# Normalised cross-attention with skip path, then LoRA-merged feed-forward layer

A Trainium2 kernel in raw Bass, and a series of changes to it. Each change is traced through the code, then its result is given.

The first block walks the batches in four column steps each: the tensor engine transposes the probabilities and forms energies, skip products and attention products as three fp16 high/low passes, while the scalar, vector and gpsimd engines normalise `x`, take the softmax and add the skip and attention parts into `xbuf`. The second block adds the LoRA product to each of the 16 weight tiles and splits the sum into fp16 halves in `W`. The third block normalises each row of `x1`, transposes it through `tbank`, splits it into `yT`, multiplies it by `W` in `mbank` and adds product and bias to `xt`. The eight PSUM banks are reused by all three blocks. Orders between engines come from semaphore counts that completing instructions raise and other engines await; the loops are written with `Fori`, with the last iteration peeled in the first and third blocks.

## The inputs

The reference program's inputs, by name, type and shape:

~~~text
x: float32 [16, 256, 2048]
ctx_1024: float32 [16, 256, 512]
L0_xattn_Wq: float32 [256, 256]
L0_xattn_Wk: float32 [256, 256]
L0_xattn_Wv: float32 [256, 256]
L0_xattn_Wskip: float32 [256, 256]
L0_ffn_lora_A: float32 [8, 16, 2048]
L0_ffn_lora_B: float32 [8, 2048, 16]
L0_ffn_W: float32 [2048, 2048]
L0_ffn_bias: float32 [2048]
L0_ffn_lora_weights: float32 [8]
~~~

## The kernel

This version passes the check below.

~~~python
from collections import namedtuple
from contextlib import ExitStack
import concourse.bass as bass
from concourse import mybir
P = 128
NC = 512
EPS = 1e-5
LORA_SCALE = 2.0
XS = 2.0 ** 10
PS = 2.0 ** 14
TOP = 2.0 ** 14
TINY = 2.0 ** -100
ALU = mybir.AluOpType
ACT = mybir.ActivationFunctionType
AX_X = mybir.AxisListType.X
F16 = mybir.dt.float16
F32 = mybir.dt.float32
U32 = mybir.dt.uint32
ABSMAX = bass.bass_isa.ReduceOp.absmax
EXPONENT = 0x7F800000
Step = namedtuple("Step", "g b h p j")
def xattn_ffn(nc, x, ctx_, wq, wk, wvT, wskipT, lora_a, lora_bT, lora_w, wT, bias, x1, out):
    B, C, N = x.shape
    M = ctx_.shape[2]
    R = lora_a.shape[0]
    CT, MT, KT, OC = C // P, M // P, N // P, N // NC
    STEPS = N // NC
    NT = NC // P
    ROWS = B * C // P
    assert CT == 2 and M == NC and R == P and STEPS == 4 and B % 2 == 0 and ROWS % 2 == 0
    def step(b, h, p, j):
        return Step(STEPS * b + j, b, h, p, j)
    def after(s, n=1):
        for _ in range(n):
            if s.j < STEPS - 1:
                s = Step(s.g + 1, s.b, s.h, s.p, s.j + 1)
            else:
                s = Step(s.g + 1, s.b + 1, s.h + s.p, 1 - s.p, 0)
        return s
    def batches(eng, body):
        with eng.Fori(0, B // 2 - 1) as i:
            for p in range(2):
                for j in range(STEPS):
                    body(step(2 * i + p, i, p, j), 2)
        for p in range(2):
            for j in range(STEPS):
                body(step(B - 2 + p, B // 2 - 1, p, j), 1 - p)
    with ExitStack() as stack:
        def sb(name, shape, dt, where=None):
            return (where or stack).enter_context(nc.sbuf_tensor(name, shape, dt))
        def sem(name):
            return stack.enter_context(nc.semaphore(name))
        bank = [stack.enter_context(nc.psum_tensor(f"bank{i}", [P, NC], F32)) for i in range(8)]
        W = sb("W", [P, KT, 2, N], F16)
        def spare(k0, k1):
            return W[:, k0:k1].rearrange("p k s n -> p (k s n)").bitcast(F32)
        xbuf = [spare(KT - 4 + 2 * p, KT - 2 + 2 * p).rearrange("p (t n) -> p t n", t=CT) for p in range(2)]
        raw = spare(KT - 5, KT - 4).rearrange("p (v n) -> p v n", v=2)
        ident = sb("ident", [P, P], F32)
        lora_b_sb = sb("lora_b_sb", [P, N], F32)
        coef = sb("coef", [P, 1], F32)
        carrier = sb("carrier", [P, 1], F32)
        wmax = sb("wmax", [P, KT], F32)
        with ExitStack() as a:
            qk_w = sb("qk_w", [P, 2, CT, C], F32, a)
            mT = sb("mT", [P, CT, C], F32, a)
            wv_sb = sb("wv_sb", [P, CT, C], F32, a)
            wsk_raw = sb("wsk_raw", [P, CT, C], F32, a)
            wsk = sb("wsk", [P, 2, CT, C], F16, a)
            ctx_sb = sb("ctx_sb", [P, CT, M], F32, a)
            xn32 = sb("xn32", [P, CT, NC], F32, a)
            xn = sb("xn", [P, 2, 2, CT, NC], F16, a)
            kk = sb("kk", [P, 2, 2, CT, M], F16, a)
            vT = sb("vT", [P, 2, 2, MT, C], F16, a)
            prob = sb("prob", [P, NT, M], F32, a)
            pT = sb("pT", [P, 2, MT, NC], F16, a)
            skip32 = sb("skip32", [P, CT, NC], F32, a)
            stats = sb("stats", [P, CT, STEPS, 6], F32, a)
            mv = sb("mv", [P, 2, CT, 2], F32, a)
            veps = sb("veps", [P, CT], F32, a)
            half = sb("half", [P, CT], F32, a)
            rstd = sb("rstd", [P, 2, CT], F32, a)
            amax = sb("amax", [P, 2], F32, a)
            gmax = sb("gmax", [P, 2], F32, a)
            cmax = sb("cmax", [P, 2], F32, a)
            pow2 = sb("pow2", [P, 2], F32, a)
            unscale = sb("unscale", [P, 2], F32, a)
            kvscale = sb("kvscale", [P, 2], F32, a)
            escale = sb("escale", [P, 2], F32, a)
            vscale = sb("vscale", [P, 2], F32, a)
            wsk_sc = sb("wsk_sc", [P, 8], F32, a)
            rowmax = sb("rowmax", [P, NT], F32, a)
            nmax = sb("nmax", [P, NT], F32, a)
            rsum = sb("rsum", [P, NT], F32, a)
            rinv = sb("rinv", [P, NT], F32, a)
            KV_STEPS = 6
            ebank, sbank, abank = bank[0:4], bank[4:6], bank[6:8]
            w_in = sem("w_in")
            wv_in = sem("wv_in")
            lora_in = sem("lora_in")
            x_in = [[sem(f"x_in{p}{j}") for j in range(STEPS)] for p in range(2)]
            ctx_in = sem("ctx_in")
            x1_out = sem("x1_out")
            ident_zero, ident_ok = sem("ident_zero"), sem("ident_ok")
            half_ok, lora_b_ok = sem("half_ok"), sem("lora_b_ok")
            mT_done, mT_ok = sem("mT_done"), sem("mT_ok")
            wsk_max, wsk_all, wsk_step = sem("wsk_max"), sem("wsk_all"), sem("wsk_step")
            wsk_hi, wsk_lo = sem("wsk_hi"), sem("wsk_lo")
            bn_done, mv_done, veps_done = sem("bn_done"), sem("mv_done"), sem("veps_done")
            rstd_done = sem("rstd_done")
            kk_done, v_done = sem("kk_done"), sem("v_done")
            kk_raw, v_raw = sem("kk_raw"), sem("v_raw")
            kv_max, kv_all, kv_step = sem("kv_max"), sem("kv_all"), sem("kv_step")
            kv_hi, kv_lo = sem("kv_hi"), sem("kv_lo")
            xn_done, xn_hi, xn_lo = sem("xn_done"), sem("xn_hi"), sem("xn_lo")
            skip_done, skip_out, x1a = sem("skip_done"), sem("skip_out"), sem("x1a")
            att_done, x1b = sem("att_done"), sem("x1b")
            e_done, max_done, nmax_done = sem("e_done"), sem("max_done"), sem("nmax_done")
            exp_done, rinv_done, prob_done = sem("exp_done"), sem("rinv_done"), sem("prob_done")
            t_done, pT_hi, pT_lo = sem("t_done"), sem("pT_hi"), sem("pT_lo")
            x_v = x.rearrange("b (t p) n -> b p t n", p=P)
            x1_v = x1.rearrange("b (t p) n -> b p t n", p=P)
            ctx_v = ctx_.rearrange("b (t p) m -> b p t m", p=P)
            block = a.enter_context(nc.Block())
            @block.sync
            def _(sp):
                for b in range(2):
                    for j in range(STEPS):
                        cols = slice(j * NC, (j + 1) * NC)
                        sp.dma_start(xbuf[b][:, :, cols], x_v[b][:, :, cols]).then_inc(x_in[b][j], 16)
                sp.wait_ge(v_done, 1)
                sp.dma_start(ctx_sb[:], ctx_v[1]).then_inc(ctx_in, 16)
                def body(s, ahead):
                    cols = slice(s.j * NC, (s.j + 1) * NC)
                    sp.wait_ge(x1b, CT * (s.g + 1))
                    sp.dma_start(x1_v[s.b][:, :, cols], xbuf[s.p][:, :, cols]).then_inc(x1_out, 16)
                    sp.wait_ge(x1_out, 16 * (s.g + 1))
                    if ahead == 2:
                        sp.dma_start(xbuf[s.p][:, :, cols], x_v[s.b + 2][:, :, cols]).then_inc(x_in[s.p][s.j], 16)
                        if s.j == 0:
                            sp.wait_ge(v_done, s.b + 2)
                            sp.dma_start(ctx_sb[:], ctx_v[s.b + 2]).then_inc(ctx_in, 16)
                batches(sp, body)
            @block.scalar
            def _(act):
                act.dma_start(ctx_sb[:], ctx_v[0]).then_inc(ctx_in, 16)
                act.dma_start(qk_w[:, 0], wq.rearrange("(t p) c -> p t c", p=P)).then_inc(w_in, 16)
                act.dma_start(qk_w[:, 1], wk.rearrange("(t p) c -> p t c", p=P)).then_inc(w_in, 16)
                act.dma_start(wv_sb[:], wvT.rearrange("(t p) c -> p t c", p=P)).then_inc(wv_in, 16)
                act.dma_start(wsk_raw[:], wskipT.rearrange("(t p) c -> p t c", p=P)).then_inc(wv_in, 16)
                act.dma_start(lora_b_sb[:], lora_bT).then_inc(lora_in, 16)
                act.dma_start(coef[:], lora_w).then_inc(lora_in, 16)
                act.wait_ge(mT_done, CT)
                for t in range(CT):
                    last = act.activation(mT[:, t, :], sbank[t][:, 0:C], ACT.Copy)
                last.then_inc(mT_ok, 1)
                def keys_values_raw(b):
                    act.wait_ge(kk_done, b + 1)
                    for t in range(CT):
                        last = act.activation(raw[:, 0, t * M:(t + 1) * M], sbank[t][:, :], ACT.Copy)
                    last.then_inc(kk_raw, 1)
                    act.wait_ge(v_done, b + 1)
                    for t in range(2):
                        last = act.activation(raw[:, 1, t * NC:(t + 1) * NC], abank[t][:, :], ACT.Copy)
                    last.then_inc(v_raw, 1)
                def keys_values_hi(b, p):
                    act.wait_ge(kv_step, KV_STEPS * b + 4)
                    for v, dst in enumerate((kk, vT)):
                        act.activation(dst[:, p, 0].rearrange("p t n -> p (t n)"), raw[:, v, :], ACT.Copy,
                                       scale=kvscale[:, v:v + 1]).then_inc(kv_hi, 1)
                def exponentials(s):
                    for t in range(NT):
                        act.wait_ge(nmax_done, NT * s.g + t + 1)
                        act.activation(prob[:, t, :], ebank[t][:, :], ACT.Exp, bias=nmax[:, t:t + 1],
                                       scale=escale[:, s.p:s.p + 1], accum_out=rsum[:, t:t + 1]).then_inc(exp_done, 1)
                def xn_hi_of(s):
                    for t in range(CT):
                        act.wait_ge(xn_done, CT * s.g + t + 1)
                        act.activation(xn[:, s.j % 2, 0, t, :], xn32[:, t, :], ACT.Copy).then_inc(xn_hi, 1)
                first = step(0, 0, 0, 0)
                xn_hi_of(first)
                act.wait_ge(wsk_step, 4)
                act.activation(wsk[:, 0].rearrange("p t c -> p (t c)"), wsk_raw[:].rearrange("p t c -> p (t c)"),
                               ACT.Copy, scale=wsk_sc[:, 5:6]).then_inc(wsk_hi, 1)
                xn_hi_of(after(first))
                keys_values_raw(0)
                keys_values_hi(0, 0)
                exponentials(first)
                def body(s, ahead):
                    for t in range(NT):
                        act.wait_ge(t_done, NT * s.g + t + 1)
                        act.activation(pT[:, 0, :, t * P:(t + 1) * P],
                                       ebank[t][:, :].rearrange("p (m n) -> p m n", m=MT), ACT.Copy).then_inc(pT_hi, 1)
                    act.wait_ge(pT_lo, NT * s.g + 1)
                    for t in range(CT):
                        act.wait_ge(skip_done, CT * s.g + t + 1)
                        act.activation(skip32[:, t, :], sbank[t][:, :], ACT.Copy,
                                       scale=wsk_sc[:, 6:7]).then_inc(skip_out, 1)
                    last = ahead == 0
                    if not (last and s.j == 3):
                        exponentials(after(s))
                    if not (last and s.j >= 2):
                        xn_hi_of(after(s, 2))
                    if ahead and s.j == 0:
                        keys_values_raw(s.b + 1)
                    if ahead and s.j == 2:
                        keys_values_hi(s.b + 1, 1 - s.p)
                batches(act, body)
            @block.gpsimd
            def _(pool):
                pool.memset(ident[:], 0.0).then_inc(ident_zero, 1)
                pool.wait_ge(ident_zero, 1)
                pool.affine_select(out=ident[:], in_=ident[:], compare_op=ALU.not_equal, fill=1.0, base=0,
                                   pattern=[[-1, P]], channel_multiplier=1).then_inc(ident_ok, 1)
                pool.memset(half[:], -0.5).then_inc(half_ok, 1)
                pool.wait_ge(half_ok, 1)
                def inverse_deviation(b, p):
                    pool.wait_ge(veps_done, b + 1)
                    pool.tensor_tensor(rstd[:, p, :], veps[:], half[:], ALU.pow).then_inc(rstd_done, 1)
                def keys_values_max():
                    pool.partition_all_reduce(gmax[:], amax[:], P, ABSMAX).then_inc(kv_all, 1)
                def normalised_lo(s):
                    for t in range(CT):
                        pool.wait_ge(xn_hi, CT * s.g + t + 1)
                        pool.tensor_tensor(xn[:, s.j % 2, 1, t, :], xn32[:, t, :], xn[:, s.j % 2, 0, t, :],
                                           ALU.subtract).then_inc(xn_lo, 1)
                first = step(0, 0, 0, 0)
                inverse_deviation(0, 0)
                normalised_lo(first)
                pool.wait_ge(wsk_max, 1)
                pool.partition_all_reduce(wsk_sc[:, 1:2], wsk_sc[:, 0:1], P, ABSMAX).then_inc(wsk_all, 1)
                normalised_lo(after(first))
                pool.wait_ge(kv_max, 2)
                keys_values_max()
                def body(s, ahead):
                    last = ahead == 0
                    cols = slice(s.j * NC, (s.j + 1) * NC)
                    for t in range(CT):
                        pool.wait_ge(skip_out, CT * s.g + t + 1)
                        pool.tensor_tensor(xbuf[s.p][:, t, cols], xbuf[s.p][:, t, cols], skip32[:, t, :],
                                           ALU.add).then_inc(x1a, 1)
                    if not (last and s.j >= 2):
                        normalised_lo(after(s, 2))
                    if ahead and s.j == 1:
                        pool.wait_ge(kv_max, 2 * (s.b + 2))
                        inverse_deviation(s.b + 1, 1 - s.p)
                        keys_values_max()
                batches(pool, body)
            @block.vector
            def _(dve):
                def chunk_stats(b, h, p, j):
                    dve.wait_ge(x_in[p][j], 16 * (h + 1))
                    for t in range(CT):
                        dve.bn_stats(stats[:, t, j, :], xbuf[p][:, t, j * NC:(j + 1) * NC]).then_inc(bn_done, 1)
                def batch_stats(b, p):
                    dve.wait_ge(bn_done, CT * STEPS * (b + 1))
                    dve.memset(carrier[:], 0.0)
                    for t in range(CT):
                        dve.bn_aggr(mv[:, p, t, :], stats[:, t].rearrange("p j s -> p (j s)")).then_inc(mv_done, 1)
                    dve.wait_ge(mv_done, CT * (b + 1))
                    dve.tensor_scalar(veps[:], mv[:, p, :, 1], EPS, XS ** -2, ALU.add, ALU.mult).then_inc(veps_done, 1)
                def normalise(s):
                    dve.wait_ge(rstd_done, s.b + 1)
                    dve.wait_ge(xn_lo, CT * s.g)
                    for t in range(CT):
                        dve.tensor_scalar(xn32[:, t, :], xbuf[s.p][:, t, s.j * NC:(s.j + 1) * NC],
                                          mv[:, s.p, t, 0:1], rstd[:, s.p, t:t + 1],
                                          ALU.subtract, ALU.mult).then_inc(xn_done, 1)
                def keys_values_amax(b):
                    for v, ready in enumerate((kk_raw, v_raw)):
                        dve.wait_ge(ready, b + 1)
                        dve.tensor_reduce(amax[:, v:v + 1], raw[:, v, :], AX_X, ALU.max,
                                          apply_absolute_value=True).then_inc(kv_max, 1)
                def keys_values_scales(b, p):
                    k = KV_STEPS * b
                    dve.wait_ge(kv_all, b + 1)
                    dve.tensor_scalar(cmax[:], gmax[:], TINY, None, ALU.max).then_inc(kv_step, 1)
                    dve.wait_ge(kv_step, k + 1)
                    dve.tensor_scalar(pow2[:].bitcast(U32), cmax[:].bitcast(U32), EXPONENT, None,
                                      ALU.bitwise_and).then_inc(kv_step, 1)
                    dve.wait_ge(kv_step, k + 2)
                    dve.tensor_scalar(unscale[:], pow2[:], 1.0 / TOP, None, ALU.mult).then_inc(kv_step, 1)
                    dve.wait_ge(kv_step, k + 3)
                    dve.reciprocal(kvscale[:], unscale[:]).then_inc(kv_step, 1)
                    dve.tensor_scalar(escale[:, p:p + 1], unscale[:, 0:1], 1.0 / (XS * C ** 0.5), None,
                                      ALU.mult).then_inc(kv_step, 1)
                    dve.tensor_scalar(vscale[:, p:p + 1], unscale[:, 1:2], 1.0 / PS, None,
                                      ALU.mult).then_inc(kv_step, 1)
                    dve.wait_ge(kv_step, k + KV_STEPS)
                def keys_values_lo(b, p):
                    for v, dst in enumerate((kk, vT)):
                        dve.wait_ge(kv_hi, 2 * b + v + 1)
                        hi, lo = (dst[:, p, q].rearrange("p t n -> p (t n)") for q in range(2))
                        dve.scalar_tensor_tensor(out=lo, in0=raw[:, v, :], scalar=kvscale[:, v:v + 1], in1=hi,
                                                 op0=ALU.mult, op1=ALU.subtract).then_inc(kv_lo, 1)
                def negated_max(s, t):
                    dve.wait_ge(e_done, NT * s.g + t + 1)
                    dve.tensor_reduce(rowmax[:, t:t + 1], ebank[t][:, :], AX_X, ALU.max).then_inc(max_done, 1)
                    dve.wait_ge(max_done, NT * s.g + t + 1)
                    dve.tensor_scalar(nmax[:, t:t + 1], rowmax[:, t:t + 1], escale[:, s.p:s.p + 1], -1.0,
                                      ALU.mult, ALU.mult).then_inc(nmax_done, 1)
                def probabilities(s, t):
                    dve.wait_ge(exp_done, NT * s.g + t + 1)
                    dve.reciprocal(rinv[:, t:t + 1], rsum[:, t:t + 1]).then_inc(rinv_done, 1)
                    dve.wait_ge(rinv_done, NT * s.g + t + 1)
                    dve.tensor_scalar(prob[:, t, :], prob[:, t, :], rinv[:, t:t + 1], PS,
                                      ALU.mult, ALU.mult).then_inc(prob_done, 1)
                def softmax(s):
                    negated_max(s, 0)
                    negated_max(s, 1)
                    for t in range(NT):
                        if t + 2 < NT:
                            negated_max(s, t + 2)
                        probabilities(s, t)
                for j in range(STEPS):
                    chunk_stats(0, 0, 0, j)
                batch_stats(0, 0)
                first = step(0, 0, 0, 0)
                normalise(first)
                dve.wait_ge(wv_in, 32)
                dve.tensor_reduce(wsk_sc[:, 0:1], wsk_raw[:].rearrange("p t c -> p (t c)"), AX_X, ALU.max,
                                  apply_absolute_value=True).then_inc(wsk_max, 1)
                dve.wait_ge(wsk_all, 1)
                dve.tensor_scalar(wsk_sc[:, 2:3], wsk_sc[:, 1:2], TINY, None, ALU.max).then_inc(wsk_step, 1)
                dve.wait_ge(wsk_step, 1)
                dve.tensor_scalar(wsk_sc[:, 3:4].bitcast(U32), wsk_sc[:, 2:3].bitcast(U32), EXPONENT, None,
                                  ALU.bitwise_and).then_inc(wsk_step, 1)
                dve.wait_ge(wsk_step, 2)
                dve.tensor_scalar(wsk_sc[:, 4:5], wsk_sc[:, 3:4], 1.0 / TOP, None, ALU.mult).then_inc(wsk_step, 1)
                dve.wait_ge(wsk_step, 3)
                dve.tensor_scalar(wsk_sc[:, 6:7], wsk_sc[:, 4:5], 1.0 / XS, None, ALU.mult).then_inc(wsk_lo, 1)
                dve.reciprocal(wsk_sc[:, 5:6], wsk_sc[:, 4:5]).then_inc(wsk_step, 1)
                normalise(after(first))
                dve.wait_ge(wsk_hi, 1)
                dve.scalar_tensor_tensor(out=wsk[:, 1].rearrange("p t c -> p (t c)"),
                                         in0=wsk_raw[:].rearrange("p t c -> p (t c)"), scalar=wsk_sc[:, 5:6],
                                         in1=wsk[:, 0].rearrange("p t c -> p (t c)"),
                                         op0=ALU.mult, op1=ALU.subtract).then_inc(wsk_lo, 1)
                keys_values_amax(0)
                keys_values_scales(0, 0)
                keys_values_lo(0, 0)
                dve.wait_ge(lora_in, 32)
                dve.tensor_scalar(lora_b_sb[:], lora_b_sb[:], coef[:, 0:1], LORA_SCALE,
                                  ALU.mult, ALU.mult).then_inc(lora_b_ok, 1)
                softmax(first)
                def body(s, ahead):
                    last = ahead == 0
                    cols = slice(s.j * NC, (s.j + 1) * NC)
                    for t in range(NT):
                        dve.wait_ge(pT_hi, NT * s.g + t + 1)
                        dve.tensor_tensor(pT[:, 1, :, t * P:(t + 1) * P],
                                          ebank[t][:, :].rearrange("p (m n) -> p m n", m=MT),
                                          pT[:, 0, :, t * P:(t + 1) * P], ALU.subtract).then_inc(pT_lo, 1)
                    if ahead and s.j == 3:
                        keys_values_lo(s.b + 1, 1 - s.p)
                    if not (last and s.j >= 2):
                        dve.wait_ge(skip_done, CT * (s.g + 1))
                        normalise(after(s, 2))
                    if not (last and s.j == 3):
                        softmax(after(s))
                    if ahead and s.j < 2:
                        for j in (2 * s.j, 2 * s.j + 1):
                            chunk_stats(s.b + 1, s.h + s.p, 1 - s.p, j)
                    if ahead and s.j == 1:
                        batch_stats(s.b + 1, 1 - s.p)
                        keys_values_amax(s.b + 1)
                    for t in range(CT):
                        dve.wait_ge(att_done, CT * s.g + t + 1)
                        dve.wait_ge(x1a, CT * s.g + t + 1)
                        dve.scalar_tensor_tensor(out=xbuf[s.p][:, t, cols], in0=abank[t][:, :],
                                                 scalar=vscale[:, s.p:s.p + 1], in1=xbuf[s.p][:, t, cols],
                                                 op0=ALU.mult, op1=ALU.add).then_inc(x1b, 1)
                    if ahead and s.j == 1:
                        keys_values_scales(s.b + 1, 1 - s.p)
                batches(dve, body)
            @block.tensor
            def _(pe):
                def three_passes(dst, lhs, rhs, k, n):
                    pe.matmul(dst, lhs[0], rhs[0], start=(k == 0), stop=False)
                    pe.matmul(dst, lhs[0], rhs[1], start=False, stop=False)
                    return pe.matmul(dst, lhs[1], rhs[0], start=False, stop=(k == n - 1))
                def keys(b):
                    pe.wait_ge(ctx_in, 16 * (b + 1))
                    for t in range(CT):
                        for k in range(CT):
                            mm = pe.matmul(sbank[t][:, :], mT[:, k, t * P:(t + 1) * P], ctx_sb[:, k, :],
                                           start=(k == 0), stop=(k == CT - 1))
                    mm.then_inc(kk_done, 1)
                def values(b):
                    for m in range(MT):
                        for k in range(CT):
                            mm = pe.matmul(abank[m // 2][:, (m % 2) * C:(m % 2 + 1) * C],
                                           ctx_sb[:, k, m * P:(m + 1) * P], wv_sb[:, k, :],
                                           start=(k == 0), stop=(k == CT - 1))
                    mm.then_inc(v_done, 1)
                def energies(s, first=False):
                    pe.wait_ge(xn_lo, CT * (s.g + 1))
                    pe.wait_ge(kv_lo, 2 * s.b + 1)
                    for t in range(NT):
                        if not first:
                            pe.wait_ge(pT_lo, NT * (s.g - 1) + t + 1)
                        for k in range(CT):
                            mm = three_passes(ebank[t][:, :],
                                              [xn[:, s.j % 2, q, k, t * P:(t + 1) * P] for q in range(2)],
                                              [kk[:, s.p, q, k, :] for q in range(2)], k, CT)
                        mm.then_inc(e_done, 1)
                pe.wait_ge(w_in, 32)
                for t in range(CT):
                    for k in range(CT):
                        mm = pe.matmul(sbank[t][:, 0:C], qk_w[:, 1, k, t * P:(t + 1) * P], qk_w[:, 0, k, :],
                                       start=(k == 0), stop=(k == CT - 1))
                    mm.then_inc(mT_done, 1)
                pe.wait_ge(mT_ok, 1)
                pe.wait_ge(wv_in, 32)
                keys(0)
                values(0)
                first = step(0, 0, 0, 0)
                energies(first, True)
                pe.wait_ge(ident_ok, 1)
                pe.wait_ge(wsk_lo, 2)
                def body(s, ahead):
                    for t in range(NT):
                        pe.wait_ge(prob_done, NT * s.g + t + 1)
                        for m in range(MT):
                            mm = pe.transpose(ebank[t][:, m * P:(m + 1) * P], prob[:, t, m * P:(m + 1) * P], ident[:])
                        mm.then_inc(t_done, 1)
                    if s.j == 1:
                        pe.wait_ge(kk_raw, s.b + 1 + (ahead > 0))
                    for t in range(CT):
                        for k in range(CT):
                            mm = three_passes(sbank[t][:, :],
                                              [wsk[:, q, k, t * P:(t + 1) * P] for q in range(2)],
                                              [xn[:, s.j % 2, q, k, :] for q in range(2)], k, CT)
                        mm.then_inc(skip_done, 1)
                    if ahead or s.j < 3:
                        energies(after(s))
                    pe.wait_ge(pT_lo, NT * (s.g + 1))
                    pe.wait_ge(kv_lo, 2 * s.b + 2)
                    if s.j == 1:
                        pe.wait_ge(v_raw, s.b + 1 + (ahead > 0))
                    for t in range(CT):
                        for m in range(MT):
                            mm = three_passes(abank[t][:, :],
                                              [vT[:, s.p, q, m, t * P:(t + 1) * P] for q in range(2)],
                                              [pT[:, q, m, :] for q in range(2)], m, MT)
                        mm.then_inc(att_done, 1)
                    if ahead and s.j == 0:
                        pe.wait_ge(skip_out, CT * (s.g + 1))
                        keys(s.b + 1)
                        pe.wait_ge(x1b, CT * (s.g + 1))
                        values(s.b + 1)
                batches(pe, body)
        with ExitStack() as w:
            stage = sb("stage", [P, 2, N], F32, w)
            lora_a_sb = sb("lora_a_sb", [P, 2, P], F32, w)
            wrow = sb("wrow", [P, 2, 4], F32, w)
            stage_in = [sem(f"stage_in{u}") for u in range(2)]
            lora_done, lora_added = sem("lora_done"), sem("lora_added")
            wrow_step, w_hi, w_lo = sem("wrow_step"), sem("w_hi"), sem("w_lo")
            W_STEPS = 5
            block = w.enter_context(nc.Block())
            def tiles(eng, body):
                with eng.Fori(0, KT // 2) as i:
                    for u in range(2):
                        body(2 * i + u, i, u)
            @block.sync
            def _(sp):
                def load(kt, u):
                    sp.dma_start(stage[:, u, :], wT[kt]).then_inc(stage_in[u], 16)
                    sp.dma_start(lora_a_sb[:, u, :], lora_a[:, bass.ts(kt, P)]).then_inc(stage_in[u], 16)
                load(0, 0)
                load(1, 1)
                with sp.Fori(0, KT // 2 - 1) as i:
                    for u in range(2):
                        sp.wait_ge(w_lo, 2 * i + u + 1)
                        load(2 * i + u + 2, u)
            @block.tensor
            def _(pe):
                pe.wait_ge(skip_out, CT * STEPS * B)
                pe.wait_ge(x1b, CT * STEPS * B)
                def body(kt, i, u):
                    pe.wait_ge(stage_in[u], 32 * (i + 1))
                    for o in range(OC):
                        pe.matmul(bank[4 * u + o][:, :], lora_a_sb[:, u, :], lora_b_sb[:, o * NC:(o + 1) * NC],
                                  start=True, stop=True).then_inc(lora_done, 1)
                tiles(pe, body)
            @block.vector
            def _(dve):
                def body(kt, i, u):
                    dve.wait_ge(stage_in[u], 32 * (i + 1))
                    for o in range(OC):
                        dve.wait_ge(lora_done, OC * kt + o + 1)
                        cols = slice(o * NC, (o + 1) * NC)
                        dve.tensor_tensor(stage[:, u, cols], bank[4 * u + o][:, :], stage[:, u, cols],
                                          ALU.add).then_inc(lora_added, 1)
                    k = W_STEPS * kt
                    dve.wait_ge(lora_added, OC * (kt + 1))
                    dve.tensor_reduce(wrow[:, u, 0:1], stage[:, u, :], AX_X, ALU.max,
                                      apply_absolute_value=True).then_inc(wrow_step, 1)
                    dve.wait_ge(wrow_step, k + 1)
                    dve.tensor_scalar(wrow[:, u, 1:2], wrow[:, u, 0:1], TINY, None, ALU.max).then_inc(wrow_step, 1)
                    dve.wait_ge(wrow_step, k + 2)
                    dve.tensor_scalar(wmax[:, bass.ds(kt, 1)].bitcast(U32), wrow[:, u, 1:2].bitcast(U32), EXPONENT,
                                      None, ALU.bitwise_and).then_inc(wrow_step, 1)
                    dve.wait_ge(wrow_step, k + 3)
                    dve.tensor_scalar(wrow[:, u, 2:3], wmax[:, bass.ds(kt, 1)], 1.0 / TOP, None,
                                      ALU.mult).then_inc(wrow_step, 1)
                    dve.wait_ge(wrow_step, k + 4)
                    dve.reciprocal(wrow[:, u, 3:4], wrow[:, u, 2:3]).then_inc(wrow_step, 1)
                    dve.wait_ge(w_hi, kt + 1)
                    dve.scalar_tensor_tensor(out=W[:, bass.ds(kt, 1), 1, :].rearrange("p k n -> p (k n)"),
                                             in0=stage[:, u, :], scalar=wrow[:, u, 3:4],
                                             in1=W[:, bass.ds(kt, 1), 0, :].rearrange("p k n -> p (k n)"),
                                             op0=ALU.mult, op1=ALU.subtract).then_inc(w_lo, 1)
                tiles(dve, body)
            @block.scalar
            def _(act):
                def body(kt, i, u):
                    act.wait_ge(wrow_step, W_STEPS * (kt + 1))
                    act.activation(W[:, bass.ds(kt, 1), 0, :].rearrange("p k n -> p (k n)"), stage[:, u, :],
                                   ACT.Copy, scale=wrow[:, u, 3:4]).then_inc(w_hi, 1)
                tiles(act, body)
        with ExitStack() as f:
            xt = sb("xt", [P, 2, N], F32, f)
            yn = sb("yn", [P, N], F32, f)
            yT = sb("yT", [P, 2, 2, KT, P], F16, f)
            bias_sb = sb("bias_sb", [P, N], F32, f)
            stats = sb("stats2", [P, OC, 6], F32, f)
            mv = sb("mv2", [P, 2], F32, f)
            veps = sb("veps2", [P, 1], F32, f)
            half = sb("half2", [P, 1], F32, f)
            rstd = sb("rstd2", [P, 1], F32, f)
            fold = sb("fold", [P, KT], F32, f)
            top = sb("top", [P, 4], F32, f)
            mbank, tbank = bank[0:4], bank[4:8]
            xt_in = [sem(f"xt_in{u}") for u in range(2)]
            bias_in = sem("bias_in")
            out_done = sem("out_done")
            half_ok, top_max, top_all, top_step = (sem(n) for n in ("half2_ok", "top_max", "top_all", "top_step"))
            fold_ok = sem("fold_ok")
            bn_done, mv_done, veps_done, rstd_done = (sem(n) for n in ("bn2", "mv2_done", "veps2_done", "rstd2_done"))
            yn_done, biased = sem("yn_done"), sem("biased")
            t_done, y_hi, y_lo = sem("t2_done"), sem("y_hi"), sem("y_lo")
            mm_done, result = sem("mm_done"), sem("result")
            x1_r = x1.rearrange("b (t p) n -> (b t) p n", p=P)
            out_r = out.rearrange("b (t p) n -> (b t) p n", p=P)
            HALF = N // 2
            block = f.enter_context(nc.Block())
            def rows(eng, body):
                with eng.Fori(0, ROWS // 2 - 1) as i:
                    for u in range(2):
                        body(2 * i + u, i, u, 2)
                for u in range(2):
                    body(ROWS - 2 + u, ROWS // 2 - 1, u, 1 - u)
            @block.sync
            def _(sp):
                sp.wait_ge(w_lo, KT)
                sp.dma_start(xt[:, 0, :], x1_r[0]).then_inc(xt_in[0], 16)
                sp.dma_start(xt[:, 1, :], x1_r[1]).then_inc(xt_in[1], 16)
                sp.dma_start(bias_sb[:], bias.partition_broadcast(P)).then_inc(bias_in, 16)
                def body(r, i, u, ahead):
                    for q in range(2):
                        sp.wait_ge(result, OC * r + 2 * (q + 1))
                        sp.dma_start(out_r[r][:, q * HALF:(q + 1) * HALF],
                                     xt[:, u, q * HALF:(q + 1) * HALF]).then_inc(out_done, 16)
                    sp.wait_ge(out_done, 32 * (r + 1))
                    if ahead == 2:
                        sp.dma_start(xt[:, u, :], x1_r[r + 2]).then_inc(xt_in[u], 16)
                rows(sp, body)
            @block.gpsimd
            def _(pool):
                pool.wait_ge(w_lo, KT)
                pool.memset(half[:], -0.5).then_inc(half_ok, 1)
                pool.wait_ge(half_ok, 1)
                pool.wait_ge(top_max, 1)
                pool.partition_all_reduce(top[:, 1:2], top[:, 0:1], P, ABSMAX).then_inc(top_all, 1)
                def prepare(r):
                    pool.wait_ge(veps_done, r + 1)
                    pool.tensor_tensor(rstd[:], veps[:], half[:], ALU.pow).then_inc(rstd_done, 1)
                def add_bias(r, u):
                    pool.wait_ge(yn_done, r + 1)
                    pool.tensor_tensor(xt[:, u, :], xt[:, u, :], bias_sb[:], ALU.add).then_inc(biased, 1)
                prepare(0)
                pool.wait_ge(bias_in, 16)
                add_bias(0, 0)
                def body(r, i, u, ahead):
                    if ahead:
                        prepare(r + 1)
                        add_bias(r + 1, 1 - u)
                rows(pool, body)
            @block.vector
            def _(dve):
                dve.tensor_reduce(top[:, 0:1], wmax[:], AX_X, ALU.max).then_inc(top_max, 1)
                dve.wait_ge(top_all, 1)
                dve.reciprocal(top[:, 2:3], top[:, 1:2]).then_inc(top_step, 1)
                dve.tensor_scalar(top[:, 3:4], top[:, 1:2], 1.0 / (TOP * XS), None, ALU.mult).then_inc(top_step, 1)
                dve.wait_ge(top_step, 2)
                dve.tensor_scalar(fold[:], wmax[:], top[:, 2:3], None, ALU.mult).then_inc(fold_ok, 1)
                def normalise(r, i, u):
                    dve.wait_ge(xt_in[u], 16 * (i + 1))
                    for o in range(OC):
                        dve.bn_stats(stats[:, o, :], xt[:, u, o * NC:(o + 1) * NC]).then_inc(bn_done, 1)
                    dve.wait_ge(bn_done, OC * (r + 1))
                    dve.memset(carrier[:], 0.0)
                    dve.bn_aggr(mv[:], stats[:].rearrange("p o s -> p (o s)")).then_inc(mv_done, 1)
                    dve.wait_ge(mv_done, r + 1)
                    dve.tensor_scalar(veps[:], mv[:, 1:2], EPS, XS ** -2, ALU.add, ALU.mult).then_inc(veps_done, 1)
                    dve.wait_ge(rstd_done, r + 1)
                    if not (isinstance(r, int) and r == 0):
                        dve.wait_ge(t_done, 4 * r)
                    dve.tensor_scalar(yn[:], xt[:, u, :], mv[:, 0:1], rstd[:, 0:1],
                                      ALU.subtract, ALU.mult).then_inc(yn_done, 1)
                def transposed_lo(r, u):
                    for k in range(KT):
                        if k % 4 == 0:
                            dve.wait_ge(y_hi, KT * r + k + 4)
                        dve.scalar_tensor_tensor(out=yT[:, u, 1, k, :], in0=tbank[k // 4][:, (k % 4) * P:(k % 4 + 1) * P],
                                                 scalar=fold[:, k:k + 1], in1=yT[:, u, 0, k, :],
                                                 op0=ALU.mult, op1=ALU.subtract).then_inc(y_lo, 1)
                def add_product(r, u, pair):
                    for o in (2 * pair, 2 * pair + 1):
                        cols = slice(o * NC, (o + 1) * NC)
                        dve.wait_ge(mm_done, OC * r + o + 1)
                        dve.scalar_tensor_tensor(out=xt[:, u, cols], in0=mbank[o][:, :], scalar=top[:, 3:4],
                                                 in1=xt[:, u, cols], op0=ALU.mult, op1=ALU.add).then_inc(result, 1)
                normalise(0, 0, 0)
                dve.wait_ge(fold_ok, 1)
                transposed_lo(0, 0)
                def body(r, i, u, ahead):
                    if ahead:
                        normalise(r + 1, i + u, 1 - u)
                    dve.wait_ge(biased, r + 1)
                    add_product(r, u, 0)
                    if ahead:
                        transposed_lo(r + 1, 1 - u)
                    add_product(r, u, 1)
                rows(dve, body)
            @block.scalar
            def _(act):
                def transposed_hi(r, u):
                    for k in range(KT):
                        if k % 4 == 0:
                            act.wait_ge(t_done, 4 * r + k // 4 + 1)
                        act.activation(yT[:, u, 0, k, :], tbank[k // 4][:, (k % 4) * P:(k % 4 + 1) * P], ACT.Copy,
                                       scale=fold[:, k:k + 1]).then_inc(y_hi, 1)
                act.wait_ge(fold_ok, 1)
                transposed_hi(0, 0)
                def body(r, i, u, ahead):
                    if ahead:
                        transposed_hi(r + 1, 1 - u)
                rows(act, body)
            @block.tensor
            def _(pe):
                def transposes(r):
                    pe.wait_ge(yn_done, r + 1)
                    for k in range(KT):
                        mm = pe.transpose(tbank[k // 4][:, (k % 4) * P:(k % 4 + 1) * P], yn[:, k * P:(k + 1) * P], ident[:])
                        if k % 4 == 3:
                            mm.then_inc(t_done, 1)
                def products(r, u, pair):
                    cols = [slice(o * NC, (o + 1) * NC) for o in (2 * pair, 2 * pair + 1)]
                    dst = [mbank[2 * pair + q][:, :] for q in range(2)]
                    for k in range(KT):
                        hi, lo = yT[:, u, 0, k, :], yT[:, u, 1, k, :]
                        for q in range(2):
                            pe.matmul(dst[q], hi, W[:, k, 0, cols[q]], start=(k == 0), stop=False)
                        for q in range(2):
                            pe.matmul(dst[q], hi, W[:, k, 1, cols[q]], start=False, stop=False)
                        for q in range(2):
                            mm = pe.matmul(dst[q], lo, W[:, k, 0, cols[q]], start=False, stop=(k == KT - 1))
                            if k == KT - 1:
                                mm.then_inc(mm_done, 1)
                transposes(0)
                def body(r, i, u, ahead):
                    pe.wait_ge(y_lo, KT * (r + 1))
                    products(r, u, 0)
                    if ahead:
                        transposes(r + 1)
                    else:
                        pe.wait_ge(result, OC * r)
                    products(r, u, 1)
                rows(pe, body)
def kernel(x, ctx_1024, L0_xattn_Wq, L0_xattn_Wk, L0_xattn_Wv, L0_xattn_Wskip, L0_ffn_lora_A, L0_ffn_lora_B,
           L0_ffn_W, L0_ffn_bias, L0_ffn_lora_weights):
    import numpy as np
    import concourse.bacc as bacc
    from concourse.bass_utils import run_bass_kernel_spmd
    c = np.ascontiguousarray
    n_lora, rank, d_in = L0_ffn_lora_A.shape
    d_out = L0_ffn_W.shape[0]
    ins = {
        "x": c(x), "ctx": c(ctx_1024), "wq": c(L0_xattn_Wq), "wk": c(L0_xattn_Wk),
        "wvT": c(np.transpose(L0_xattn_Wv)), "wskipT": c(np.transpose(L0_xattn_Wskip)),
        "lora_a": c(np.reshape(L0_ffn_lora_A, (n_lora * rank, d_in))),
        "lora_bT": c(np.reshape(np.transpose(L0_ffn_lora_B, (0, 2, 1)), (n_lora * rank, d_out))),
        "lora_w": c(np.reshape(np.repeat(L0_ffn_lora_weights, rank), (n_lora * rank, 1))),
        "wT": c(np.reshape(np.transpose(L0_ffn_W), (d_in // P, P, d_out))),
        "bias": c(L0_ffn_bias),
    }
    nc = bacc.Bacc("TRN2", target_bir_lowering=False, num_devices=1)
    aps = [nc.dram_tensor(f"in_{k}", a.shape, mybir.dt.from_np(a.dtype), kind="ExternalInput").ap()
           for k, a in ins.items()]
    x1 = nc.dram_tensor("x1", x.shape, F32, kind="Internal").ap()
    out = nc.dram_tensor("out_x", x.shape, F32, kind="ExternalOutput").ap()
    xattn_ffn(nc, *aps, x1, out)
    r = run_bass_kernel_spmd(nc, [{f"in_{k}": a for k, a in ins.items()}], core_ids=[0])
    return r.results[0]["out_x"]
~~~

## The check

Each version is built for the chip and then run in the instruction-level simulator with its race detector on. The run must end, and the outputs must be finite and agree with the reference within bounds. A version can fail by a data race (a PSUM bank conflict among them), a semaphore race, a deadlock, NaN or inf, wrong values, a read of memory that it has not written, or a refusal by the build. The simulator fills memory that was never written with NaN and refuses most reads of bytes that still belong to an earlier tile.

## Change 1, to the kernel above

~~~diff
--- before.py
+++ after.py
@@ -191,7 +191,7 @@
                         act.wait_ge(t_done, NT * s.g + t + 1)
                         act.activation(pT[:, 0, :, t * P:(t + 1) * P],
                                        ebank[t][:, :].rearrange("p (m n) -> p m n", m=MT), ACT.Copy).then_inc(pT_hi, 1)
-                    act.wait_ge(pT_lo, NT * s.g + 1)
+                    act.wait_ge(x1a, CT * s.g)
                     for t in range(CT):
                         act.wait_ge(skip_done, CT * s.g + t + 1)
                         act.activation(skip32[:, t, :], sbank[t][:, :], ACT.Copy,
@@ -424,6 +424,7 @@
                         for m in range(MT):
                             mm = pe.transpose(ebank[t][:, m * P:(m + 1) * P], prob[:, t, m * P:(m + 1) * P], ident[:])
                         mm.then_inc(t_done, 1)
+                    pe.wait_ge(skip_out, CT * s.g)
                     if s.j == 1:
                         pe.wait_ge(kk_raw, s.b + 1 + (ahead > 0))
                     for t in range(CT):
@@ -436,6 +437,7 @@
                         energies(after(s))
                     pe.wait_ge(pT_lo, NT * (s.g + 1))
                     pe.wait_ge(kv_lo, 2 * s.b + 2)
+                    pe.wait_ge(x1b, CT * s.g)
                     if s.j == 1:
                         pe.wait_ge(v_raw, s.b + 1 + (ahead > 0))
                     for t in range(CT):
@@ -660,6 +662,7 @@
                 def products(r, u, pair):
                     cols = [slice(o * NC, (o + 1) * NC) for o in (2 * pair, 2 * pair + 1)]
                     dst = [mbank[2 * pair + q][:, :] for q in range(2)]
+                    pe.wait_ge(result, OC * r)
                     for k in range(KT):
                         hi, lo = yT[:, u, 0, k, :], yT[:, u, 1, k, :]
                         for q in range(2):
@@ -676,8 +679,6 @@
                     products(r, u, 0)
                     if ahead:
                         transposes(r + 1)
-                    else:
-                        pe.wait_ge(result, OC * r)
                     products(r, u, 1)
                 rows(pe, body)
 def kernel(x, ctx_1024, L0_xattn_Wq, L0_xattn_Wk, L0_xattn_Wv, L0_xattn_Wskip, L0_ffn_lora_A, L0_ffn_lora_B,
~~~

The change makes the scalar engine wait on `x1a` instead of `pT_lo` before writing `skip32`, adds `skip_out` and `x1b` waits on the tensor engine, and moves the `result` wait to the head of `products`. Two things are to be checked: whether `skip32` is rewritten only after gpsimd has added its previous contents, and whether each `result` wait in `products` can be met without progress from that same call.

`skip32` is written by the scalar engine's copy and read by gpsimd's add into `xbuf`, which raises `x1a` when it completes. With `CT` equal to 2, steps before `s.g` give 2 × `s.g`, the count in `act.wait_ge(x1a, CT * s.g)`; at step 0 it is 0. Both earlier adds have therefore read `skip32` before it is rewritten. Those adds need `skip_out` and `xn_hi` counts that the scalar engine raised in earlier bodies or the prologue, and in places `veps_done`, `wsk_max` and `kv_max`, which the vector engine raises without scalar body `s.g`, so this wait ends.

The vector engine raises `result` four times a row. `pe.wait_ge(result, OC * r)` asks for 4 × r, all from rows before r. The last two of row r-1 need `mm_done` up to 4 × r, raised by `products(r-1, u, 1)`, and `transposed_lo(r)` ahead of them needs `transposes(r)`; the tensor engine issued both before row r's body. No wait needs its own call.

The added `skip_out` and `x1b` waits ask for 2 × `s.g`, also owed by earlier steps only: `softmax(s)`, ahead of that `x1b`, uses energies issued in the previous body.

Verdict: it passes the check.

Result: the version passed the check.

## Change 2, on top of change 1

~~~diff
--- before.py
+++ after.py
@@ -187,6 +187,7 @@
                 keys_values_hi(0, 0)
                 exponentials(first)
                 def body(s, ahead):
+                    act.wait_ge(att_done, CT * s.g)
                     for t in range(NT):
                         act.wait_ge(t_done, NT * s.g + t + 1)
                         act.activation(pT[:, 0, :, t * P:(t + 1) * P],
@@ -482,6 +483,7 @@
                 pe.wait_ge(x1b, CT * STEPS * B)
                 def body(kt, i, u):
                     pe.wait_ge(stage_in[u], 32 * (i + 1))
+                    pe.wait_ge(lora_added, OC * kt)
                     for o in range(OC):
                         pe.matmul(bank[4 * u + o][:, :], lora_a_sb[:, u, :], lora_b_sb[:, o * NC:(o + 1) * NC],
                                   start=True, stop=True).then_inc(lora_done, 1)
@@ -608,8 +610,7 @@
                     dve.wait_ge(mv_done, r + 1)
                     dve.tensor_scalar(veps[:], mv[:, 1:2], EPS, XS ** -2, ALU.add, ALU.mult).then_inc(veps_done, 1)
                     dve.wait_ge(rstd_done, r + 1)
-                    if not (isinstance(r, int) and r == 0):
-                        dve.wait_ge(t_done, 4 * r)
+                    dve.wait_ge(t_done, 4 * r)
                     dve.tensor_scalar(yn[:], xt[:, u, :], mv[:, 0:1], rstd[:, 0:1],
                                       ALU.subtract, ALU.mult).then_inc(yn_done, 1)
                 def transposed_lo(r, u):
@@ -655,6 +656,7 @@
             def _(pe):
                 def transposes(r):
                     pe.wait_ge(yn_done, r + 1)
+                    pe.wait_ge(y_lo, KT * r)
                     for k in range(KT):
                         mm = pe.transpose(tbank[k // 4][:, (k % 4) * P:(k % 4 + 1) * P], yn[:, k * P:(k + 1) * P], ident[:])
                         if k % 4 == 3:
~~~

The change adds waits on `att_done`, `lora_added` and `y_lo` before `pT`, the LoRA banks and `tbank` are written, and makes the `t_done` wait in `normalise` unconditional. Two things are to be checked: whether the count `OC * kt` of `lora_added` is always reached without the matmuls that wait for it, and whether the count `CT * s.g` of `att_done` is always reached without the scalar body that waits for it.

The vector engine raises `lora_added` once per add, `OC` = 4 times a tile, so `OC * kt` is the total of tiles 0 to kt-1 and is 0 for the first. Those adds need `lora_done` from the matmuls of earlier tiles and `stage_in[u]` from loads that are free for the first two tiles and then gated by `w_lo` counts of earlier tiles. Between tiles the vector engine also waits on `w_hi`, which the scalar engine raises after five `wrow_step` increments. Nothing there needs tile kt's matmuls, so the count is reached.

The tensor engine raises `att_done` twice a step, so `CT * s.g` is the total before step `s.g`. The last of these products waits for `pT_lo` at `NT * s.g`, fed by the scalar copies of body `s.g`-1. Its `kv_lo`, `v_raw` and `x1b` counts, and the `skip_out` and `xn_lo` that the skip products and `energies(after(s))` ahead of it need, rest on scalar work in earlier bodies or the prologue. The count is reached before scalar body `s.g` does anything.

`transposes(r + 1)` asks for `y_lo` at `KT * (r + 1)`, which the tensor body's first line already met; `t_done` at row 0 asks for 0.

Verdict: it passes the check.

Result: the version passed the check.

## Change 3, to the kernel above

~~~diff
--- before.py
+++ after.py
@@ -612,8 +612,7 @@
                                       ALU.subtract, ALU.mult).then_inc(yn_done, 1)
                 def transposed_lo(r, u):
                     for k in range(KT):
-                        if k % 4 == 0:
-                            dve.wait_ge(y_hi, KT * r + k + 4)
+                        dve.wait_ge(y_hi, KT * r + k + 1)
                         dve.scalar_tensor_tensor(out=yT[:, u, 1, k, :], in0=tbank[k // 4][:, (k % 4) * P:(k % 4 + 1) * P],
                                                  scalar=fold[:, k:k + 1], in1=yT[:, u, 0, k, :],
                                                  op0=ALU.mult, op1=ALU.subtract).then_inc(y_lo, 1)
@@ -653,6 +652,7 @@
             def _(pe):
                 def transposes(r):
                     pe.wait_ge(yn_done, r + 1)
+                    pe.wait_ge(y_lo, KT * r)
                     for k in range(KT):
                         mm = pe.transpose(tbank[k // 4][:, (k % 4) * P:(k % 4 + 1) * P], yn[:, k * P:(k + 1) * P], ident[:])
                         if k % 4 == 3:
~~~

The change makes `transposed_lo` wait on `y_hi` once per tile instead of once per four tiles, and adds a `y_lo` wait at the head of `transposes`. Two things are to be checked: whether the scalar and vector engines never access the same bank of `tbank` at the same time, and whether the count `KT * r` of `y_lo` is always reached without the transposes that wait for it.

Tile k lies in `tbank[k // 4]`, so tiles 0 to 3 fill one bank: 4 × 128 fp32 columns are 2048 bytes on 128 partitions. The scalar engine waits on `t_done` only where `k % 4 == 0`, then copies the four tiles back to back and raises `y_hi` once each. The vector engine now waits with `dve.wait_ge(y_hi, KT * r + k + 1)`. In row 0, tile 0, that is 1, met as soon as the scalar copy of tile 0 completes. The vector engine may then read `tbank[0]` while the scalar copies of tiles 1, 2 and 3 still read it; nothing orders tile 3's read against it. The Trainium skill's PSUM page states that two engines on one bank and quadrant collide, reads against reads and disjoint columns included.

`transposes(0)` asks for a `y_lo` of 0. `transposes(r + 1)` asks for `KT * (r + 1)`, the count already met by the first line of the same tensor body, from `transposed_lo(r)` on tiles transposed earlier. That wait ends; the unordered reads of one bank remain, and on the chip reads that collide mostly return wrong data.

Verdict: it fails with a data race.

Result: the version failed with a data race.

~~~text
PsumBankConflict: PSUM bank conflict (core 0): DVE READ(bank4) and the earlier Activation READ(bank4) both use PSUM bank 4, partitions 0-31, and nothing orders them: the earlier instruction is Activation instruction #894 and engine DVE is only synchronized with Activation instructions through #891. Two engines may not access one 2048-byte PSUM bank within the same 32-partition quadrant at the same time, reads included and whether or not their bytes overlap (here partitions 0-127 on Activation and 0-127 on DVE): the bank is one single-ported RAM per partition and the hardware does not arbitrate. On trn2 the NEFF runs to completion and NRT reports TRAINIUM_NC_ERROR_TYPE_PSUM_COLLISION (NRT_EXEC_COMPLETED_WITH_ERR, code 1004), a colliding read can return corrupted data and a colliding Activation or DVE write is mostly dropped; measured for every pairing of a PE write, an Activation read or write and a DVE read or write in one block, clean across quadrants and across banks. Order the two with a semaphore wait, or put them on different banks. (neuron-cc's scheduler fences such pairs, in a pass concourse does not run; Tile serializes the accesses to each PSUM bank.)
[cut]
~~~

## Change 4, to the kernel above

This one passes the check and is taken as given; a later change starts from it.

~~~diff
--- before.py
+++ after.py
@@ -606,8 +606,7 @@
                     dve.wait_ge(mv_done, r + 1)
                     dve.tensor_scalar(veps[:], mv[:, 1:2], EPS, XS ** -2, ALU.add, ALU.mult).then_inc(veps_done, 1)
                     dve.wait_ge(rstd_done, r + 1)
-                    if not (isinstance(r, int) and r == 0):
-                        dve.wait_ge(t_done, 4 * r)
+                    dve.wait_ge(t_done, 4 * r)
                     dve.tensor_scalar(yn[:], xt[:, u, :], mv[:, 0:1], rstd[:, 0:1],
                                       ALU.subtract, ALU.mult).then_inc(yn_done, 1)
                 def transposed_lo(r, u):
~~~

## Change 5, on top of change 2

~~~diff
--- before.py
+++ after.py
@@ -192,7 +192,7 @@
                         act.wait_ge(t_done, NT * s.g + t + 1)
                         act.activation(pT[:, 0, :, t * P:(t + 1) * P],
                                        ebank[t][:, :].rearrange("p (m n) -> p m n", m=MT), ACT.Copy).then_inc(pT_hi, 1)
-                    act.wait_ge(x1a, CT * s.g)
+                    act.wait_ge(pT_lo, NT * s.g + 1)
                     for t in range(CT):
                         act.wait_ge(skip_done, CT * s.g + t + 1)
                         act.activation(skip32[:, t, :], sbank[t][:, :], ACT.Copy,
~~~

The change makes the scalar engine wait on `pT_lo` for `NT * s.g + 1`, instead of on `x1a` for `CT * s.g`, before it writes `skip32`. Two things are to be checked: whether that count of `pT_lo` implies that gpsimd has finished reading the previous step's `skip32`, and whether the vector engine can reach that count while the scalar engine waits for it.

Gpsimd raises `x1a` after each add that reads `skip32`, twice a step. Vector body `s.g`-1 runs, near its end, a loop whose second pass waits for `x1a` at 2 × (`s.g`-1) + 2 = 2 × `s.g`. Only past that wait does the vector engine issue the first subtraction of body `s.g`, the one that raises `pT_lo` to `NT * s.g + 1`. That count therefore implies that both adds of the previous step have finished reading `skip32`. At step 0 there is nothing earlier to protect.

The first subtraction waits for `pT_hi` at `NT * s.g + 1`, raised by the scalar copy for t = 0, which stands before the new wait. To leave body `s.g`-1 the vector engine needs `exp_done` for step `s.g`, `x1a` fed by `skip_out`, and `att_done`. The scalar engine supplied the first two in its previous body and awaits the third at the head of this one. Where that vector body is one with `s.j == 1`, it may also need `kv_all`, which needs `xn_hi`, again from the previous scalar body. None needs the `skip32` copy of step `s.g`, so no circle closes.

Verdict: it passes the check.

Result: the version passed the check.

## Change 6, on top of change 4

~~~diff
--- before.py
+++ after.py
@@ -187,6 +187,7 @@
                 keys_values_hi(0, 0)
                 exponentials(first)
                 def body(s, ahead):
+                    act.wait_ge(att_done, CT * s.g)
                     for t in range(NT):
                         act.wait_ge(t_done, NT * s.g + t + 1)
                         act.activation(pT[:, 0, :, t * P:(t + 1) * P],
@@ -424,6 +425,7 @@
                         for m in range(MT):
                             mm = pe.transpose(ebank[t][:, m * P:(m + 1) * P], prob[:, t, m * P:(m + 1) * P], ident[:])
                         mm.then_inc(t_done, 1)
+                    pe.wait_ge(skip_out, CT * s.g)
                     if s.j == 1:
                         pe.wait_ge(kk_raw, s.b + 1 + (ahead > 0))
                     for t in range(CT):
@@ -480,6 +482,7 @@
                 pe.wait_ge(x1b, CT * STEPS * B)
                 def body(kt, i, u):
                     pe.wait_ge(stage_in[u], 32 * (i + 1))
+                    pe.wait_ge(lora_added, OC * kt)
                     for o in range(OC):
                         pe.matmul(bank[4 * u + o][:, :], lora_a_sb[:, u, :], lora_b_sb[:, o * NC:(o + 1) * NC],
                                   start=True, stop=True).then_inc(lora_done, 1)
@@ -675,8 +678,6 @@
                     products(r, u, 0)
                     if ahead:
                         transposes(r + 1)
-                    else:
-                        pe.wait_ge(result, OC * r)
                     products(r, u, 1)
                 rows(pe, body)
 def kernel(x, ctx_1024, L0_xattn_Wq, L0_xattn_Wk, L0_xattn_Wv, L0_xattn_Wskip, L0_ffn_lora_A, L0_ffn_lora_B,
~~~

The change adds waits on `att_done`, `skip_out` and `lora_added` ahead of later writes, and removes the last row's `result` wait before `products(r, u, 1)`. Two things are to be checked: whether the count `OC * kt` of `lora_added` is always reached without the matmuls that wait for it, and whether every row's `products(r, u, 1)` writes `mbank[2:4]` only after the previous row's `add_product` has read it.

The vector engine raises `lora_added` four times a tile, and `OC * kt` is 4 × kt, the total of tiles 0 to kt-1. Those adds need `lora_done` from matmuls issued earlier, `stage_in[u]` from loads, and `w_hi` from the scalar engine, none of which follows tile kt's matmuls. This wait ends.

`products(r, u, 1)` writes `mbank[2:4]`; the previous row's `add_product(r-1, ..., 1)` reads them. Where `ahead` is nonzero, `transposes(r + 1)` stands between and waits for `yn_done` at r+2. The vector engine raises that in `normalise(r + 1)`, after that `add_product`, so the order holds.

In the last row, r = `ROWS - 1`, `ahead` is 0 and no `transposes` is issued. The tensor engine's last wait is `y_lo` at `KT * (r + 1)`. On the vector queue `transposed_lo(r)` raises it before `add_product(r-1, ..., 1)` reads `mbank[2]`. After 96 matmuls into `mbank[0:2]`, which are no order, the first `start=True` matmul writes `mbank[2]` with nothing ordering it behind that read.

Verdict: it fails with a data race.

Result: the version failed with a data race.

~~~text
PsumBankConflict: PSUM bank conflict (core 0): PE WRITE(bank2) and the earlier DVE READ(bank2) both use PSUM bank 2, partitions 0-31, and nothing orders them: the earlier instruction is DVE instruction #2951 and engine PE is only synchronized with DVE instructions through #2950. Two engines may not access one 2048-byte PSUM bank within the same 32-partition quadrant at the same time, reads included and whether or not their bytes overlap (here partitions 0-127 on DVE and 0-127 on PE): the bank is one single-ported RAM per partition and the hardware does not arbitrate. On trn2 the NEFF runs to completion and NRT reports TRAINIUM_NC_ERROR_TYPE_PSUM_COLLISION (NRT_EXEC_COMPLETED_WITH_ERR, code 1004), a colliding read can return corrupted data and a colliding Activation or DVE write is mostly dropped; measured for every pairing of a PE write, an Activation read or write and a DVE read or write in one block, clean across quadrants and across banks. Order the two with a semaphore wait, or put them on different banks. (neuron-cc's scheduler fences such pairs, in a pass concourse does not run; Tile serializes the accesses to each PSUM bank.)
[cut]
~~~
